# A change to a kernel

A Trainium2 kernel in raw Bass. Each change is traced through the code before it is run; then its result is given, and at the end why.

## The inputs

The reference program's inputs, by name, type and shape:

~~~text
L0_attn_x: float32 [2, 1024, 128]
L0_attn_ln_w: float32 [2, 128]
L0_attn_ln_b: float32 [2, 128]
L0_attn_in_proj_w: float32 [2, 644, 128]
L0_attn_conv_w: float32 [2, 384, 4]
L0_attn_conv_b: float32 [2, 384]
L0_attn_dt_bias: float32 [2, 4]
L0_attn_A_log: float32 [2, 4]
L0_attn_D: float32 [2, 4]
L0_attn_rms_w: float32 [2, 256]
L0_attn_out_proj_w: float32 [2, 128, 256]
L0_ffn_w_up: float32 [512, 128]
L0_ffn_w_down: float32 [128, 512]
L1_attn_Wr: float32 [1024, 128]
L1_attn_br: float32 [1024]
L1_attn_Wk: float32 [1024, 128]
L1_attn_bk: float32 [1024]
L1_attn_Wv: float32 [1024, 128]
L1_attn_bv: float32 [1024]
L1_attn_Wo: float32 [128, 1024]
L1_attn_bo: float32 [128]
L1_attn_time_decay: float32 [1024]
L1_attn_U: float32 [1024]
L1_ffn_gate_weight: float32 [16, 128]
L1_ffn_e_bias: float32 [16]
L1_ffn_gate_proj: float32 [16, 64, 128]
L1_ffn_up_proj: float32 [16, 64, 128]
L1_ffn_down_proj: float32 [16, 128, 64]
~~~

## The kernel

This version passes the check below. Parts that the changes do not touch are left out, as marked.

~~~python
import math
from contextlib import ExitStack
import numpy as np
import concourse.bass as bass
from concourse import mybir
F32 = mybir.dt.float32
F32R = mybir.dt.float32r
ACT = mybir.ActivationFunctionType
ALU = mybir.AluOpType
AX = mybir.AxisListType
P = 128
D = 128
NB = 2
T = 1024
TT = 512
NT = T // TT
NL = 2
DI = 256
DS = 64
NH = DI // DS
Q = 128
NC = TT // Q
DC = 4
LN_EPS = 1e-5
# ... lines 25 to 55 stand in the diff
        wout_in, wout = sb("m_wout_in", [P, 2, D]), sb("m_wout", [P, 2, D])
        par = sb("m_par", [P, N_IT, N_PAR])
        row = sb("m_row", [P, 2, N_IT, NH])
        arow = sb("m_arow", [P, N_IT, NH])
        again = sb("m_again", [P, N_IT + 1])
        eps = sb("m_eps", [P, 1])
        xc, sq, rstd, u = sb("m_xc", [P, TT]), sb("m_sq", [P, TT]), sb("m_rstd", [P, TT]), sb("m_u", [P, TT])
        acc = sb("m_acc", [P, 3, TT])
        raw, neg, l1p = sb("m_raw", [P, NC, NH]), sb("m_neg", [P, NC, NH]), sb("m_l1p", [P, NC, NH])
        two = lambda name, shape, dt=F32: [sb(f"m_{name}{b}", shape, dt) for b in range(NB)]
        pre = two("pre", [P, 3, DC - 1 + TT])
        xs, bt, ct, zs = two("xs", [P, 2, TT]), two("bt", [DS, TT]), two("ct", [DS, TT]), two("zs", [P, 2, TT])
        dt, a, decay, ddt = two("dt", [P, NC, NH]), two("a", [P, NC, NH]), two("decay", [P, 3, NC, NH]), two("ddt", [P, NC, NH])
        a_hi, a_lo = two("a_hi", [P, NC, NH], F32R), two("a_lo", [P, NC, NH], F32R)
        state, y = two("state", [DS, NH, DS]), two("y", [P, 2, TT])
        sq2, rstd2, o = sb("m_sq2", [P, 2, TT]), sb("m_rstd2", [P, TT]), sb("m_o", [P, TT])
        par2 = lambda name, shape, dt=F32: [sb(f"m_{name}{k}", shape, dt) for k in range(2)]
        st_hi, st_lo = par2("st_hi", [P, NH, Q], F32R), par2("st_lo", [P, NH, Q], F32R)
        L, gm, mt = par2("L", [P, NH, Q]), par2("gm", [P, Q]), par2("mt", [P, NH, Q])
        xdt, xdec, btok = par2("xdt", [P, NH, DS]), par2("xdec", [P, NH, DS]), par2("btok", [P, DS])
        yo, yt = par2("yo", [P, NH, DS]), par2("yt", [P, NH * DS])
        faded = sb("m_faded", [DS, NH, DS])
        bank = [ps(f"m_bank{k}", [P, TT]) for k in range(3)]
        p_diff = ps("m_pdiff", [P, NH, Q])
        p_gt = ps("m_pgt", [P, 512])
        p_y = ps("m_py", [P, 2, NH, DS])
        p_ds = ps("m_pds", [DS, NH * DS])
        p_yt = ps("m_pyt", [P, 2, 2, Q])
        p_g = p_gt[:, 0:Q]
        p_xtok = p_gt[:, Q:Q + NH * DS]
        p_btok = p_gt[:, Q + NH * DS:Q + NH * DS + DS]
        BANK = dict(mean=0, var=1, dt=2, x1=0, bc=1, x0=2, sums=0, z0=2, ms=0, out=1, z1=0)
        place = {n: bank[k][:, :] for n, k in BANK.items()}
        p_dt, p_sums = bank[BANK["dt"]][:, 0:NC * NH], bank[BANK["sums"]][:, 0:3 * NC * NH]
        PARTS = (("x1", DI + P, 1), ("bc", 2 * DI, 2), ("x0", DI, 0))
        s_const, s_x0, s_x, s_par, s_win, s_wout, s_eps, s_arow, s_prep, s_low = (sem("m_s_" + n) for n in (
            "const", "x0", "x", "par", "win", "wout", "eps", "arow", "prep", "low"))
        (mean_full, xc_ready, sq_ready, var_full, lnv_ready, rstd_ready, u1_ready, u_ready, dt_full, raw_ready, neg_ready,
         e_ready, l1p_ready, dt_ready, a_ready, ahi_ready, alo_ready, cum_full, decay_ready, ddt_ready, x_full, z0_full, z1_full,
         z0_read, z1_read, halo_ready, silu_done, y_ready, sq2_ready, ms_full, ms_read, rstd2_ready, out_full, o_ready,
         h_ready) = (sem("m_" + n) for n in (
            "mean_f xc_r sq_r var_f lnv_r rstd_r u1_r u_r dt_f raw_r neg_r e_r l1p_r dt_r a_r ahi_r alo_r cum_f decay_r "
            "ddt_r x_f z0_f z1_f z0_read z1_read halo_r silu_d y_r sq2_r ms_f ms_read rstd2_r out_f o_r h_r").split())
        x_read, conv_step = sem("m_x_read"), sem("m_conv_s")
        (steps_ready, diff_full, L_ready, gt_full, gt_free, gm_ready, mt_ready, y_full, ds_full, faded_ready, yo_ready,
         yt_ready, pyt_full) = (sem("m_" + n) for n in (
            "steps_r diff_f L_r gt_f gt_free gm_r mt_r y_f ds_f faded_r yo_r yt_r pyt_f").split())
        pyt_free = sem("m_pyt_free")
        state_ready = sem("m_state_r")
        n_const, n_x, N_PARS = 16 * len(c_dram), 16 * NB, 16 * 3
        def heads(x):
            return x.unsqueeze(2).broadcast_to([x.shape[0], NH, DS])
        def flat(x):
            return x.rearrange("p a n -> p (a n)")
        def pars(it, col):
            return flat(par[:, bass.ds(it, 1), col:col + 1])
        def tile_in(b, it):
            return XH[:, b, bass.ds(it * TT, TT)]
        def tile_out(b, it):
            return XH[:, b, bass.ds((it + NT) * TT, TT)]
# ... lines 116 to 126 left out
        sem.start(but=(s_const, s_x0, s_x, s_par, s_win, s_wout))
        block = ctx.enter_context(nc.Block())
        @block.sync
        def _(sp):
            sp.dma_start(XH[:, 0, 0:TT], x_dram[:, 0, 0:TT]).then_inc(s_x0, 16)
            for dst, src in c_dram:
                sp.dma_start(dst, src).then_inc(s_const, 16)
            for dst, src in ((par[:, :, :], par_d), (row[:, :, :, :], row_d), (again[:, :], again_d)):
                sp.dma_start(dst, src).then_inc(s_par, 16)
            sp.dma_start(win[:, :], win_d[0]).then_inc(s_win, 16)
            sp.dma_start(XH[:, 0, TT:T], x_dram[:, 0, TT:]).then_inc(s_x, 16)
            for b in range(1, NB):
                sp.dma_start(XH[:, b, 0:T], x_dram[:, b, :]).then_inc(s_x, 16)
            sp.dma_start(wout_in[:, :, :], wout_d[0]).then_inc(s_wout, 16)
            for dst, src in later:
                sp.dma_start(dst, src).then_inc(s_later, 16)
            with sp.Fori(1, N_IT) as it:
                sp.wait_ge(z1_full, START + NB * it)
                sp.dma_start(win[:, :], win_d[bass.ds(it, 1)].rearrange("a p n -> (a p) n")).then_inc(s_win, 16)
                sp.wait_ge(s_prep, START + it)
                sp.dma_start(wout_in[:, :, :], wout_d[bass.ds(it, 1)].rearrange("a p k n -> (a p) k n")).then_inc(s_wout, 16)
        @block.gpsimd
        def _(pool):
            mul = lambda out, x, w: nc.gpsimd.tensor_tensor(out, x, w, ALU.mult)
            def halves(m, b):
# ... lines 152 to 166 left out
            def fade(m, b, c):
                pool.wait_ge(state_ready, START + m * (NC + 1) + 1 + c)
                mul(faded[:, :, :], state[b][:, :, :], heads(decay[b][0:DS, 2, c, :])).then_inc(faded_ready, 1)
# ... lines 170 to 175 left out
            halves(0, 0)
# ... lines 177 to 179 left out
            def body(m, now, nxt, prv):
                b, g = now[0], m * NC
                for c in range(NC):
# ... lines 183 to 187 left out
                    if c >= NC - 2 and nxt:
                        if c == NC - 2:
                            halves(m + 1, nxt[0])
# ... lines 191 to 201 left out
        def _(pe):
# ... lines 203 to 211 left out
            def project(name, lo, full):
                mm(place[name], win[:, lo:lo + P], u[:, :], start=True, stop=True).then_inc(full, 1)
            def project_dt(m, b, it):
# ... lines 215 to 218 left out
                for c in range(NC):
                    last = mm(p_dt[:, c * NH:(c + 1) * NH], u[:, c * Q:(c + 1) * Q], win[:, 2 * DI + 2 * DS:],
# ... lines 221 to 233 left out
            def sums(m, b):
                pe.wait_ge(a_ready, START + m + 1)
                pe.wait_ge(x_read, START + 3 * m + 1)
                for k, w in enumerate((tri, low, ones)):
# ... lines 238 to 278 left out
            def project_out(m, b, it, bank_left):
# ... lines 280 to 282 left out
                for k in range(2):
                    last = mm(place["out"], wout[:, k, :], y[b][:, k, :], start=(k == 0), stop=(k == 1))
# ... lines 285 to 344 left out
        def _(act):
# ... lines 346 to 383 left out
            def decays(m, b):
                act.wait_ge(cum_full, START + m + 1)
                f(decay[b][:, :, :, :].rearrange("p k c h -> p (k c h)"), p_sums, ACT.Exp).then_inc(decay_ready, 1)
# ... lines 387 to 406 left out
            f(arow[:, :, :], row[:, 1, :, :], ACT.Exp).then_inc(s_arow, 1)
# ... lines 408 to 445 left out
        def _(dve):
# ... lines 447 to 456 left out
            def softplus_in(m, it):
                dve.wait_ge(dt_full, START + m + 1)
                v.tensor_tensor(raw[:, :, :], p_dt.rearrange("p (c h) -> p c h", h=NH),
                                row[:, 0, bass.ds(it, 1), :].broadcast_to([P, NC, NH]), ALU.add).then_inc(raw_ready, 1)
# ... lines 461 to 478 left out
            def halo(m, b, it):
                dve.wait_ge(conv_step, START + m * 9 + 9)
                v.tensor_scalar(pre[b][:, :, 0:DC - 1], pre[b][:, :, TT:], again[:, bass.ds(it + 1, 1)], None, ALU.mult)\
                    .then_inc(halo_ready, 1)
            def decays(m, b):
                dve.wait_ge(decay_ready, START + m + 1)
                v.tensor_tensor(ddt[b][:, :, :], decay[b][:, 1, :, :], dt[b][:, :, :], ALU.mult).then_inc(ddt_ready, 1)
            def clear_state(b, it):
                v.tensor_scalar(state[b][:, :, :], state[b][:, :, :], again[0:DS, bass.ds(it, 1)], None, ALU.mult)\
# ... lines 488 to 498 left out
            def chunk_back(g, b, c):
                k = c % 2
                dve.wait_ge(y_full, START + g + 1)
                v.tensor_tensor(yo[k][:, :, :], p_y[:, 1, :, :], heads(decay[b][:, 0, c, :]), ALU.mult).then_inc(yo_ready, 1)
# ... lines 503 to 520 left out
            def prepare_out(it):
                dve.wait_ge(out_full, START + it * NB)
                dve.wait_ge(s_wout, 16 * (it + 1))
                for k in range(2):
                    last = v.tensor_scalar(wout[:, k, :], wout_in[:, k, :], pars(it, C_RW + k), None, ALU.mult)
# ... lines 526 to 541 left out
            dve.wait_ge(s_arow, START + 1)
            v.tensor_scalar(arow[:, :, :], arow[:, :, :], -1.0, None, ALU.mult).then_inc(s_arow, 1)
            dve.wait_ge(s_arow, START + 2)
            softplus_out(0, 0, 0)
            for k in range(DC - 1):
                for j in range(3):
                    convolve(0, 0, 0, k, j)
            halo(0, 0, 0)
            decays(0, 0)
            clear_state(0, 0)
            chunk_front(0, 0, 0, 0)
            def body(m, now, nxt, prv):
                b, it = now
                g = m * NC
                if nxt:
                    centre(m + 1, *nxt)
                chunk_front(g + 1, m, b, 1)
                chunk_back(g, b, 0)
                if prv:
                    skip(m * 2 - 1, *prv, 1)
                if nxt:
                    scale(m + 1)
                chunk_front(g + 2, m, b, 2)
                if prv:
                    gate(m - 1, prv[0])
                chunk_back(g + 1, b, 1)
                if nxt:
                    softplus_in(m + 1, nxt[1])
                if nxt:
                    softplus_out(m + 1, *nxt)
                chunk_front(g + 3, m, b, 3)
                if nxt:
                    convolve(m + 1, *nxt, 0, 0)
                chunk_back(g + 2, b, 2)
                if nxt:
                    convolve(m + 1, *nxt, 0, 1)
                    convolve(m + 1, *nxt, 0, 2)
                skip(m * 2, b, it, 0)
                if nxt:
                    for k in range(1, DC - 1):
                        for j in range(3):
                            convolve(m + 1, *nxt, k, j)
                    halo(m + 1, *nxt)
                    decays(m + 1, nxt[0])
                chunk_back(g + 3, b, 3)
                if prv:
                    normed(m - 1)
                if b == 0:
                    prepare_out(it)
                if nxt:
                    clear_state(*nxt)
                    chunk_front(g + 4, m + 1, nxt[0], 0)
            def finish(m, prv):
                skip(m * 2 - 1, *prv, 1)
                gate(m - 1, prv[0])
                normed(m - 1)
            dve.wait_ge(s_x, n_x)
# ... lines 599 to 609 stand in the diff
        xn_hi, xn_lo = sb("f_xn_hi", [P, NTILE, TT], F32R), sb("f_xn_lo", [P, NTILE, TT], F32R)
        hid, hsq = sb("f_hid", [P, FB, TT]), sb("f_hsq", [P, FB, TT])
        hid_hi, hid_lo = sb("f_hid_hi", [P, FB, TT], F32R), sb("f_hid_lo", [P, FB, TT], F32R)
        o, sq2, r2, rstd2 = tile("o"), tile("sq2"), tile("r2"), tile("rstd2")
        up_t, down_t = sb("f_up_t", [P, FB * P], F32R), sb("f_down_t", [P, FB * P], F32R)
        asum, thr, nthr = sb("f_asum", [P, 2]), sb("f_thr", [P, 2]), sb("f_nthr", [P, 2])
        mneg = sb("f_mneg", [P, 2, FB * P])
        eps, tiny, guard = sb("f_eps", [P, 1]), sb("f_tiny", [P, 1]), sb("f_guard", [P, 1])
        p_back, p_down, p_ms = ps("f_pback", [P, TT]), ps("f_pdown", [P, TT]), ps("f_pms", [P, TT])
        p_up = [ps(f"f_pup{j}", [P, TT]) for j in range(FB)]
        p_front = p_up
        (s_eps, asum_ready, alpha_full, thr_ready, neg_ready, tern_ready, high_ready, sum_ready,
         mean_full, xc_ready, sq_ready, var_full, lv_ready, rstd_ready, x1_ready, lnv_ready, ratio_ready, root_ready,
         lroot_ready, r_ready, xn_ready,
         xnhi_ready, xnlo_ready, up_full, hid_ready, hsq_ready, hsq2_ready, hsum_ready, hi_ready, lo_ready, ms2_full, r2_step, r2_ready, down_full, o_ready,
         s2_ready, mean2_full, xc2_ready, sq2_ready, var2_full, lv2_ready, rstd2_ready, x2_ready) = (sem("f_" + n) for n in (
            "eps_r asum_r alpha_f thr_r neg_r tern_r high_r sum_r mean_f xc_r sq_r var_f lv_r rstd_r x1_r lnv_r ratio_r root_r lroot_r r_r xn_r "
            "xnhi_r xnlo_r up_f hid_r hsq_r hsq2_r hsum_r hi_r lo_r ms2_f r2_step r2_r down_f o_r s2_r mean2_f xc2_r sq2_r var2_f lv2_r rstd2_r "
            "x2_r").split())
        sem.start()
        block = ctx.enter_context(nc.Block())
        def of(x, i):
            return x[:, bass.ds(i, 1), :].rearrange("p a t -> p (a t)")
        def tiles(engine, body):
            body(0, True, False)
            with engine.Fori(1, NTILE - 1) as i:
                body(i, False, False)
            body(NTILE - 1, False, True)
        @block.gpsimd
        def _(pool):
            mul = lambda out, a, b: nc.gpsimd.tensor_tensor(out, a, b, ALU.mult)
            nc.gpsimd.memset(eps[:, :], LN_EPS)
            nc.gpsimd.memset(tiny[:, :], 1e-19)
            nc.gpsimd.memset(guard[:, :], 1e-8).then_inc(s_eps, 1)
            nc.gpsimd.memset(XP[:, :, 0:1], 0.0)
            nc.gpsimd.memset(XP[:, :, TT + 1:], 0.0)
            pool.wait_ge(s_weights, n_weights)
            for k, (w, hi, lo) in enumerate(split):
                nc.gpsimd.tensor_copy(hi, w).then_inc(high_ready, 1)
                pool.wait_ge(high_ready, START + k + 1)
                nc.gpsimd.tensor_tensor(lo, w, hi.bitcast(F32), ALU.subtract)
            pool.wait_ge(xn_ready, START + NTILE)
            def body(i, first, last):
                for j in range(FB // 2):
                    pool.wait_ge(hid_ready, START + i * FB + j + 1)
                    mul(hsq[:, j, :], hid[:, j, :], hid[:, j, :]).then_inc(hsq_ready, 1)
            tiles(pool, body)
        @block.tensor
        def _(pe):
            mm = nc.tensor.matmul
            def project_up(i, first):
                pe.wait_ge(xnlo_ready, START + i + 1)
                for j in range(FB):
                    if not first:
                        pe.wait_ge(hid_ready, START + (i - 1) * FB + j + 1)
                    w = up_t[:, j * P:(j + 1) * P]
                    mm(p_up[j][:, :], w, of(xn_hi, i), start=True, stop=False)
# ... lines 667 to 689 left out
            pe.wait_ge(s_weights, n_weights)
# ... lines 691 to 771 left out
        def _(dve):
# ... lines 773 to 799 left out
            def norm2(i):
                dve.wait_ge(rstd2_ready, START + i + 1)
                v.tensor_tensor(XP[:, bass.ds(i, 1), 1:TT + 1].rearrange("p a n -> p (a n)"), o[:, :], rstd2[:, :], ALU.mult)\
                    .then_inc(x2_ready, 1)
            for b in range(NB):
                v.tensor_tensor(x1[:, b * NT:(b + 1) * NT, :].rearrange("p a n -> p (a n)"), X[:, b, :], H[:, b, :], ALU.add)\
                    .then_inc(sum_ready, 1)
            dve.wait_ge(s_weights, n_weights)
            parts = ((up[:, :], up_t), (down[:, :, :].rearrange("p k n -> p (k n)"), down_t))
            for k, (w, _) in enumerate(parts):
                v.tensor_reduce(asum[:, k:k + 1], w, AX.X, ALU.add, apply_absolute_value=True).then_inc(asum_ready, 1)
            for i in range(NTILE):
                dve.wait_ge(mean_full, START + i + 1)
                v.tensor_tensor(of(x1, i), of(x1, i), p_front[i][:, :], ALU.subtract).then_inc(xc_ready, 1)
            dve.wait_ge(alpha_full, START + 1)
            v.tensor_scalar(thr[:, :], p_ms[:, 0:2], 0.5 / (D * FB * P), None, ALU.mult)
            v.tensor_scalar(nthr[:, :], p_ms[:, 0:2], -0.5 / (D * FB * P), None, ALU.mult).then_inc(thr_ready, 1)
            dve.wait_ge(thr_ready, START + 1)
            for k, (w, w_t) in enumerate(parts):
                v.tensor_scalar(mneg[:, k, :], w, nthr[:, k:k + 1], None, ALU.is_lt).then_inc(neg_ready, 1)
            for k, (w, w_t) in enumerate(parts):
                dve.wait_ge(neg_ready, START + k + 1)
                v.scalar_tensor_tensor(w_t[:, :], w, thr[:, k:k + 1], mneg[:, k, :], ALU.is_gt, ALU.subtract).then_inc(tern_ready, 1)
            for i in range(NTILE):
                dve.wait_ge(lnv_ready, START + i + 1)
                v.tensor_tensor(of(hsq, i), of(hsq, i), of(r, i), ALU.subtract).then_inc(ratio_ready, 1)
            for i in range(NTILE):
                dve.wait_ge(rstd_ready, START + i + 1)
                v.tensor_tensor(of(x1, i), of(x1, i), of(sq, i), ALU.mult).then_inc(x1_ready, 1)
            for i in range(NTILE):
                dve.wait_ge(r_ready, START + i + 1)
                dve.wait_ge(x1_ready, START + i + 1)
                v.tensor_tensor(of(r, i), of(x1, i), of(hsq, i), ALU.mult).then_inc(xn_ready, 1)
                dve.wait_ge(xn_ready, START + i + 1)
                v.tensor_scalar(of(xn_hi, i), of(r, i), 1.0, None, ALU.mult).then_inc(xnhi_ready, 1)
                dve.wait_ge(xnhi_ready, START + i + 1)
                v.tensor_tensor(of(xn_lo, i), of(r, i), of(xn_hi, i).bitcast(F32), ALU.subtract).then_inc(xnlo_ready, 1)
            def body(i, first, last):
                halve(i, 0)
                sum_squares(i)
                if not first:
                    centre2(i - 1)
                    square2(i - 1)
                for j in range(1, FB):
                    halve(i, j)
                if not first:
                    norm2(i - 1)
                out_scale(i)
            tiles(dve, body)
            centre2(NTILE - 1)
            square2(NTILE - 1)
            norm2(NTILE - 1)
            dve.wait_ge(x2_ready, START + NTILE)
            for b in range(NB):
                for t in range(1, NT):
                    before, behind = XP[:, b * NT + t - 1, :], XP[:, b * NT + t, :]
                    v.tensor_copy(before[:, TT + 1:], behind[:, 1:2])
                    v.tensor_copy(behind[:, 0:1], before[:, TT:TT + 1])
EPS = math.exp(-1 / 12)
EPS_RKV = (EPS / 2, EPS + 0.3 / 11, EPS)
NF = 8
# ... lines 861 to 872 stand in the diff
        neg_w = sb("w_neg_w", [P, NF])
        dec_hi, dec_lo = sb("w_dec_hi", [2, NF * P], F32R), sb("w_dec_lo", [2, NF * P], F32R)
        ubk, nbr = sb("w_ubk", [P, NF]), sb("w_nbr", [P, NF])
        eps, onec = sb("w_eps", [P, 1]), sb("w_one", [P, 1])
        RING = 4
        ring = lambda name, shape: [sb(f"w_{name}{k}", shape) for k in range(RING)]
        V, er, G = ring("V", [P, TT]), ring("er", [P, TT]), ring("G", [P, 4, TT])
        AB, O = ring("AB", [P, 2, TT]), ring("O", [P, TT])
        CS = ring("CS", [P, 2, 1 + TT])
        carry = sb("w_carry", [P, NF, 2])
        s, sq, r = (SCR[:, :, :].rearrange("p b t -> p (b t)")[:, k * TT:(k + 1) * TT] for k in range(3))
        pk = [ps(f"w_pk{k}", [P, TT]) for k in range(2)]
        pv = [ps(f"w_pv{k}", [P, TT]) for k in range(2)]
        pr = [ps(f"w_pr{k}", [P, TT]) for k in range(2)]
        pacc, pst = ps("w_pacc", [P, TT]), ps("w_pst", [P, TT])
        (s_eps, s_small, s_prep, mix1, mix_ready, k_full, k_read, kw_full, kw_read, v_full, v_read, r_full, er_read, clip_ready, er1_ready,
         ev_ready, cs_ready, ab_ready, dn_ready, ln_ready, rd_ready, o_ready, o_used, s_ready, mean_full, xc_ready,
         sq_ready, var_full, lv_ready, rstd_ready, x3_ready, halo, carry_ready, dec_ready) = [sem(f"w_s{i}_{n}") for i, n in enumerate(
             "eps small prep mix1 mix k_full k_read kw_full kw_read v_full v_read r_full er clip er1 ev cs ab dn ln rd o o_used "
             "s mean xc sq var lv rstd x3 halo carry dec".split())]
        sem.start()
        block = ctx.enter_context(nc.Block())
        xp = XP[:, :, :]
        xf = X[:, :, :].rearrange("p b t -> p (b t)")
        def tiles(engine, body):
            body(0, True, False)
            with engine.Fori(1, NTILE - 1) as i:
                body(i, False, False)
            body(NTILE - 1, False, True)
        def mix(i, j):
            if j == 0:
                return xf[:, bass.ds(i * TT, TT)]
            return mix_kv[:, bass.ds(i, 1), j - 1, :].rearrange("p a t -> p (a t)")
        @block.gpsimd
        def _(pool):
            nc.gpsimd.memset(eps[:, :], LN_EPS)
            nc.gpsimd.memset(onec[:, :], 1.0).then_inc(s_eps, 1)
            def body(i, first, last):
                for f in range(NF):
                    k, n = f % RING, i * NF + f
                    pool.wait_ge(cs_ready, START + n + 1)
                    if not (first and f < RING):
                        pool.wait_ge(o_ready, START + n - RING + 1)
                    nc.gpsimd.tensor_tensor(AB[k][:, :, :], CS[k][:, :, 0:TT], G[k][:, 2:4, :], ALU.add).then_inc(ab_ready, 1)
                    pool.wait_ge(ab_ready, START + n + 1)
                    pool.wait_ge(er1_ready, START + n + 1)
                    nc.gpsimd.tensor_tensor(er[k][:, :], AB[k][:, 1, :], er[k][:, :], ALU.mult).then_inc(dn_ready, 1)
            tiles(pool, body)
        @block.tensor
        def _(pe):
            mm = nc.tensor.matmul
            def project(f, n, first, x):
                k, fs = f % 2, slice(f * P, (f + 1) * P)
                old = not (first and f < 2)
                if old:
                    pe.wait_ge(kw_read, START + n - 1)
                mm(pk[k][:, :], wk[:, fs], x(1), start=True, stop=True).then_inc(k_full, 1)
                if old:
                    pe.wait_ge(v_read, START + n - 1)
                mm(pv[k][:, :], wv[:, fs], x(2), start=True, stop=True).then_inc(v_full, 1)
                if old:
                    pe.wait_ge(er_read, START + n - 1)
                mm(pr[k][:, :], wr[:, fs], x(0), start=True, stop=True).then_inc(r_full, 1)
# ... lines 936 to 940 left out
            def collect(f, n, tile):
                pe.wait_ge(o_ready, START + n + 1)
                if f == 0 and tile is not None:
                    pe.wait_ge(s_ready, START + tile)
                mm(pacc[:, :], wo[:, f, :], O[f % RING][:, :], start=(f == 0), stop=(f == NF - 1)).then_inc(o_used, 1)
# ... lines 946 to 953 left out
            pe.wait_ge(s_weights, n_weights)
# ... lines 955 to 980 left out
        def _(act):
            a = nc.scalar.activation
            def front(f, n, i, first):
# ... lines 984 to 990 left out
                a(V[k][:, :], pv[b][:, :], ACT.Identity, bias=par[:, f, BV:BV + 1]).then_inc(v_read, 1)
# ... lines 992 to 996 left out
                a(G[k][:, 1, :], pk[b][:, :], ACT.Exp, bias=later[:, f, bass.ds(i, 1)]).then_inc(kw_read, 1)
# ... lines 998 to 1003 left out
            def before(i):
                for j, e in enumerate(EPS_RKV):
# ... lines 1006 to 1039 left out
        def _(dve):
            v = nc.vector
            def blend(i):
                for j, e in enumerate(EPS_RKV):
# ... lines 1044 to 1048 left out
            def front(f, n, i, first):
# ... lines 1050 to 1058 left out
                v.tensor_tensor(CS[k][:, :, 0], carry[:, f, :], keep[:, bass.ds(i, 1)].broadcast_to([P, 2]), ALU.mult).then_inc(halo, 1)
# ... lines 1060 to 1075 left out
                if not (first and f < RING):
                    dve.wait_ge(o_used, START + n - RING + 1)
                v.tensor_tensor(O[k][:, :], AB[k][:, 0, :], er[k][:, :], ALU.mult).then_inc(o_ready, 1)
            def total(i):
                dve.wait_ge(o_used, START + (i + 1) * NF)
                dve.wait_ge(x3_ready, START + i)
                v.scalar_tensor_tensor(s[:, :], pacc[:, :], bo[:, :], xp[:, bass.ds(i, 1), 1:TT + 1].rearrange("p a t -> p (a t)"),
                                       ALU.add, ALU.add).then_inc(s_ready, 1)
            def centre(i):
                dve.wait_ge(mean_full, START + i + 1)
                v.tensor_tensor(s[:, :], s[:, :], pst[:, :], ALU.subtract).then_inc(xc_ready, 1)
            def scale(i):
                dve.wait_ge(rstd_ready, START + i + 1)
                v.tensor_tensor(xf[:, bass.ds(i * TT, TT)], s[:, :], r[:, :], ALU.mult).then_inc(x3_ready, 1)
            dve.wait_ge(s_weights, n_weights)
            v.tensor_scalar(neg_w[:, :], par[:, :, DECAY], 0.0, -1.0, ALU.max, ALU.mult).then_inc(dec_ready, 1)
            v.tensor_tensor(ubk[:, :], par[:, :, U_], par[:, :, BK], ALU.add)
            v.tensor_scalar(nbr[:, :], par[:, :, BR], -1.0, None, ALU.mult)
            v.memset(carry[:, :, :], 0.0)
            dve.wait_ge(dec_ready, START + 1)
            v.tensor_tensor(later[:, :, :], neg_w[:, :].unsqueeze(2).broadcast_to([P, NF, NTILE]),
                            behind[:, :].unsqueeze(1).broadcast_to([P, NF, NTILE]), ALU.mult).then_inc(s_small, 1)
            blend(0)
            v.tensor_scalar(decay[0:1, :], decay[0:1, :], 0.0, -1.0, ALU.max, ALU.mult).then_inc(dec_ready, 1)
            v.tensor_copy(t_in[:, :], t_rem[:, :])
            dve.wait_ge(dec_ready, START + 2)
            v.tensor_copy(dec_hi[:, :], decay[:, :]).then_inc(dec_ready, 1)
            dve.wait_ge(dec_ready, START + 3)
            v.tensor_tensor(dec_lo[:, :], decay[:, :], dec_hi[:, :].bitcast(F32), ALU.subtract).then_inc(s_prep, 1)
            dve.wait_ge(s_small, START + 1)
            dve.wait_ge(s_eps, START + 1)
            def body(i, first, last):
                for f in range(NF):
                    n = i * NF + f
                    front(f, n, i, first)
                    if f >= 2:
                        back(f - 2, n - 2, first)
                    elif not first:
                        back(f - 2 + NF, n - 2, False)
                    if not first:
                        if f == 2:
                            total(i - 1)
                        if f == 4:
                            centre(i - 1)
                        if f == 7:
                            scale(i - 1)
                    if f == 5 and not last:
                        blend(i + 1)
            tiles(dve, body)
            for f in range(NF - 2, NF):
                back(f, (NTILE - 1) * NF + f, False)
            total(NTILE - 1)
            centre(NTILE - 1)
            scale(NTILE - 1)
NE, NG, I = 16, 4, 64
NPR = NE * I // P
# ... lines 1132 to 1142 stand in the diff
        logit = [sb(f"e_logit{k}", [NE, TT]) for k in range(2)]
        comb_f, comb_t = sb("e_comb_f", [NE, TT]), sb("e_comb_t", [P, NTILE * TT], F32R)
        tok = lambda name, *n: sb(f"e_{name}", [P, NTILE * NC, *n])
        ex, sc, sfc = tok("ex", NE), tok("sc", NE), tok("sfc", NE)
        mx, mn = tok("mx", NE // 2), tok("mn", NE // 2)
        t1, t2, t3, gs = tok("t1", NG), tok("t2", NG), tok("t3", NG), tok("gs", NG)
        ggt, geq, gcnt, masked = tok("ggt", NG, NG), tok("geq", NG, NG), tok("gcnt", NG), tok("masked", NE)
        top8, above, n_above, equal, count, chosen = (tok("top8", 8), tok("above", NE), tok("n_above"), tok("equal", NE),
                                                      tok("count", NE), tok("chosen", NE))
        comb_now = sb("e_comb_now", [P, NC, NE])
        w, den, rden, comb = tok("w", NE), tok("den"), tok("rden"), tok("comb", NE)
        RING = 4
        ring = lambda name, dt=F32: [sb(f"e_{name}{k}", [P, TT], dt) for k in range(RING)]
        sg, gu, av, av_hi, av_lo = ring("sg"), ring("gu"), ring("av"), ring("av_hi", F32R), ring("av_lo", F32R)
        s, sq, r = sb("e_s", [P, TT]), sb("e_sq", [P, TT]), sb("e_r", [P, TT])
        pg = [ps(f"e_pg{k}", [P, TT]) for k in range(2)]
        pu = [ps(f"e_pu{k}", [P, TT]) for k in range(2)]
        pc, py, pm, pl = ps("e_pc", [P, TT]), ps("e_py", [P, TT]), ps("e_pm", [P, TT]), ps("e_pl", [P, TT])
        (s_eps, x_hi_ready, x_lo_ready, sel_ready, comb0, chain, lg_full, lg_ready, lt_full, ex_ready, all_ready, comb_ready, ct_full,
         cf_ready, chi_ready, ct_ready, g_full, g_read, u_full, c_full, gu_ready, av_ready, hi_ready, lo_ready, y_step, s_ready,
         mean_full, xc_ready, sq_ready, var_full, lv_ready, rstd_ready, out_ready, s_out) = [
             sem(f"e_s{i}_{n}") for i, n in enumerate(
                 "eps x_hi x_lo sel comb0 chain lg_f lg lt_f ex all comb ct_f cf chi ct g_f g_r u_f c_f gu av hi lo y s mean xc sq "
                 "var lv rstd out store".split())]
        sem.start(but=(s_out,))
        block = ctx.enter_context(nc.Block())
        xf, of = X[:, :, :].rearrange("p b t -> p (b t)"), OUT[:, :, :].rearrange("p b t -> p (b t)")
        def tiles(engine, body):
            body(0, True, False)
            with engine.Fori(1, NTILE - 1) as i:
                body(i, False, False)
            body(NTILE - 1, False, True)
        @block.sync
        def _(sp):
            with sp.Fori(0, NTILE) as i:
                sp.wait_ge(out_ready, START + i + 1)
                sp.dma_start(out_dram[:, bass.ds(i * TT, TT)], of[:, bass.ds(i * TT, TT)]).then_inc(s_out, 16)
            sp.wait_ge(s_out, 16 * NTILE)
        @block.gpsimd
        def _(pool):
            nc.gpsimd.memset(eps[:, :], LN_EPS).then_inc(s_eps, 1)
            with pool.Fori(0, NTILE) as i:
                t = bass.ds(i * TT, TT)
                pool.wait_ge(x_hi_ready, START + i + 1)
                nc.gpsimd.tensor_tensor(x_lo[:, t], xf[:, t], x_hi[:, t].bitcast(F32), ALU.subtract).then_inc(x_lo_ready, 1)
            def body(i, first, last):
                for j in range(NPR):
                    k, n = j % RING, i * NPR + j
                    pool.wait_ge(hi_ready, START + n + 1)
                    if not (first and j < RING):
                        pool.wait_ge(y_step, START + n - RING + 1)
                    nc.gpsimd.tensor_tensor(av_lo[k][:, :], av[k][:, :], av_hi[k][:, :].bitcast(F32), ALU.subtract)\
                        .then_inc(lo_ready, 1)
            tiles(pool, body)
        @block.tensor
        def _(pe):
# ... lines 1199 to 1220 left out
            def collect(j, n, i):
                pe.wait_ge(lo_ready, START + n + 1)
                if j == 0 and i is not None:
# ... lines 1224 to 1227 left out
            def logits(i):
                mm((pl, py)[i % 2][0:NE, :], gw[:, :], xf[:, i * TT:(i + 1) * TT], start=True, stop=True).then_inc(lg_full, 1)
# ... lines 1230 to 1246 left out
            pe.wait_ge(s_weights, n_weights)
# ... lines 1248 to 1284 left out
        def _(act):
# ... lines 1286 to 1333 left out
            act.wait_ge(s_weights, n_weights)
            act.wait_ge(comb0, START + 2)
            a(sel2[0:NE, :], sel[:, :], ACT.Copy)
            a(sel2[LO:LO + NE, :], sel[:, :], ACT.Copy).then_inc(sel_ready, 1)
# ... lines 1338 to 1362 left out
        def _(dve):
# ... lines 1364 to 1366 left out
            def route(group, lo, hi):
# ... lines 1368 to 1381 left out
                step(v.tensor_tensor(sfc, sc, ebias[:, :].unsqueeze(1).broadcast_to([P, k, NE]), ALU.add))
# ... lines 1383 to 1402 left out
                before = below[:, :, :].unsqueeze(1).broadcast_to([P, k, NG, NG])
# ... lines 1404 to 1411 left out
                step(v.tensor_reduce(gcnt, ggt, AX.X, ALU.add))
# ... lines 1413 to 1426 left out
                step(v.tensor_reduce(n_above, above, AX.X, ALU.add))
# ... lines 1428 to 1431 left out
                step(v.tensor_tensor_scan(flat(count), inner[:, 0:k * NE], flat(equal), 0.0, ALU.mult, ALU.add))
# ... lines 1433 to 1441 left out
                step(v.tensor_reduce(den, w, AX.X, ALU.add))
# ... lines 1443 to 1475 left out
            def scale(i):
                dve.wait_ge(rstd_ready, START + i + 1)
                v.tensor_tensor(of[:, bass.ds(i * TT, TT)], s[:, :], r[:, :], ALU.mult).then_inc(out_ready, 1)
            v.memset(comb_t[:, :].bitcast(F32), 0.0).then_inc(comb0, 1)
            v.memset(sel2[:, :].bitcast(F32), 0.0).then_inc(comb0, 1)
            dve.wait_ge(s_weights, n_weights)
            for _ in route(0, 0, 1):
                pass
            choose(0, True)
            gate(0, 0)
            low_weights(0)
            def body(i, first, last):
                steps = route(1, 1, NTILE) if first else iter(())
                for j in range(NPR):
                    n = i * NPR + j
                    weigh(j, n, first)
                    for _ in range(2):
                        next(steps, None)
                    if j < NPR - 1:
                        gate(j + 1, n + 1)
                    elif not last:
                        gate(0, n + 1)
                    if j < NPR - 1:
                        for _ in range(3):
                            next(steps, None)
                    if not first:
                        if j == 1:
                            total(i - 1)
                        if j == 2:
                            centre(i - 1)
                        if j == 4:
                            scale(i - 1)
                    if not last and j == (NPR - 1 if first else 4):
                        for _ in steps:
                            pass
                        choose(i + 1, False)
                    if not last and j == (NPR - 1 if first else 6):
                        low_weights(i + 1)
            tiles(dve, body)
            total(NTILE - 1)
            centre(NTILE - 1)
            scale(NTILE - 1)
def constants():
    i = np.arange(P)
    le, gt = i[:, None] <= i[None, :], i[:, None] > i[None, :]
    parts = [le, gt, np.ones((P, P)), np.eye(P), np.full((P, P), 1 / D), np.full((P, P), 1 / DI)]
    return np.stack(parts, 1).astype(np.float32)
def program(nc, d):
    with ExitStack() as ctx:
        def sb(name, shape, dt=F32, scope=ctx):
            return scope.enter_context(nc.sbuf_tensor(name, shape, dt))
        full = lambda x: x[tuple(slice(None) for _ in x.shape)]
        XP = sb("XP", [P, NTILE, TP])
        C = sb("C", [P, 6, P])
        cst = tuple(C[:, k, :] for k in range(6))
        late = ["wr", "wk", "wv", "wo", "decay", "t_rem", "w_par", "bo", "keep", "behind", "gw", "ebias", "sel", "inner", "below"]
# ... lines 1532 to 1552 stand in the diff
    z = {k: np.asarray(v) for k, v in inputs.items()}
    f = np.ascontiguousarray
    feat = lambda x: f(x.reshape(-1, P).T)
    blocks = lambda w: f(w.T.reshape(-1, P, w.shape[0]).transpose(1, 0, 2))
    its = lambda x: np.repeat(x, NT, axis=0)
    per = lambda x: x.reshape(NL, -1, P).transpose(0, 2, 1)
    arrays = {
        "x": feat(z["L0_attn_x"]).reshape(P, NB, T),
        "win": its(f(z["L0_attn_in_proj_w"].transpose(0, 2, 1))),
        "wout": its(f(z["L0_attn_out_proj_w"].transpose(0, 2, 1).reshape(NL, 2, P, D).transpose(0, 2, 1, 3))),
        "par": f(its(np.concatenate([
            per(z["L0_attn_ln_w"]), per(z["L0_attn_ln_b"]),
            z["L0_attn_conv_w"].reshape(NL, 3, P, DC).transpose(0, 2, 1, 3).reshape(NL, P, 3 * DC),
            per(z["L0_attn_conv_b"]), per(np.repeat(z["L0_attn_D"], DS, axis=1)), per(z["L0_attn_rms_w"])], 2)).transpose(1, 0, 2)),
        "row": f(np.broadcast_to(its(np.stack([z["L0_attn_dt_bias"], z["L0_attn_A_log"]], 1)).transpose(1, 0, 2), (P, 2, N_IT, NH))),
        "again": f(np.broadcast_to(np.arange(N_IT + 1) % NT > 0, (P, N_IT + 1)).astype(np.float32)),
        "cst": constants(),
        "f_up": f(z["L0_ffn_w_up"].T), "f_down": blocks(z["L0_ffn_w_down"]),
        "wr": f(z["L1_attn_Wr"].T), "wk": f(z["L1_attn_Wk"].T), "wv": f(z["L1_attn_Wv"].T), "wo": blocks(z["L1_attn_Wo"]),
        "decay": f(np.stack([z["L1_attn_time_decay"], z["L1_attn_bk"]])),
        "t_rem": np.stack([TT - 1 - np.arange(TT), np.ones(TT)]).astype(np.float32),
        "w_par": f(np.stack([z["L1_attn_U"], z["L1_attn_bk"], z["L1_attn_br"], z["L1_attn_bv"],
                             z["L1_attn_time_decay"]], -1).reshape(NF, P, 5).transpose(1, 0, 2)),
        "bo": f(z["L1_attn_bo"][:, None]),
        "keep": f(np.broadcast_to(np.arange(NTILE) % NT > 0, (P, NTILE)).astype(np.float32)),
        "behind": f(np.broadcast_to(T - TT * (np.arange(NTILE) % NT + 1), (P, NTILE)).astype(np.float32)),
        "gw": f(z["L1_ffn_gate_weight"].T), "ebias": f(np.broadcast_to(z["L1_ffn_e_bias"], (P, NE))),
        "gp": f(z["L1_ffn_gate_proj"].reshape(NE * I, D).T), "eup": f(z["L1_ffn_up_proj"].reshape(NE * I, D).T),
        "dp": f(z["L1_ffn_down_proj"].transpose(0, 2, 1).reshape(NPR, P, D).transpose(1, 0, 2)),
        "sel": f(np.repeat(np.eye(NE), I, axis=1).astype(np.float32)),
        "inner": f(np.broadcast_to(np.arange(NTILE * NC * NE) % NE > 0, (P, NTILE * NC * NE)).astype(np.float32)),
        "below": f(np.broadcast_to(np.arange(NG)[:, None] > np.arange(NG)[None, :], (P, NG, NG)).astype(np.float32)),
    }
    nc = bacc.Bacc("TRN2", target_bir_lowering=False, num_devices=1)
    d = {n: nc.dram_tensor(f"in_{n}", a.shape, mybir.dt.from_np(a.dtype), kind="ExternalInput").ap() for n, a in arrays.items()}
    d["out"] = nc.dram_tensor("out_y", (P, NB * T), F32, kind="ExternalOutput").ap()
    program(nc, d)
    r = run_bass_kernel_spmd(nc, [{f"in_{n}": a for n, a in arrays.items()}], core_ids=[0])
    y = np.asarray(r.results[0]["out_y"])
    return f(y.T.reshape(NB, T, D))
~~~

## The check

Each version is built for the chip and then run in the instruction-level simulator with its race detector on. The run must end, and the outputs must be finite and agree with the reference within bounds. A version can fail by a data race, a semaphore race, a deadlock, NaN or inf, wrong values, a read of memory that it has not written, or a refusal by the build. The simulator fills memory that was never written with NaN and refuses most reads of bytes that still belong to an earlier tile.

## Change 1, to the kernel above

~~~diff
--- before.py
+++ after.py
@@ -25,31 +25,28 @@
 START = 1
 N_IT = NL * NT
 C_LNW, C_LNB, C_CW, C_CB, C_D, C_RW, N_PAR = 0, 1, 2, 14, 17, 19, 21
-def tensors(nc, ctx):
-    sems = []
-    def give_back():
-        nc.clear_and_free_semaphores(sems)
-        nc.all_engine_barrier()
-    ctx.callback(give_back)
+def tensors(nc, ctx, sems):
+    mine = []
     def sb(name, shape, dt=F32):
         return ctx.enter_context(nc.sbuf_tensor(name, shape, dt))
     def ps(name, shape, dt=F32):
         return ctx.enter_context(nc.psum_tensor(name, shape, dt))
     def sem(name):
-        sems.append(nc.alloc_semaphore(name=name))
-        return sems[-1]
+        mine.append(nc.alloc_semaphore(name=name))
+        sems.append(mine[-1])
+        return mine[-1]
     def start(but=()):
         engines = (nc.vector, nc.scalar, nc.tensor, nc.gpsimd, nc.sync)
-        for i, s in enumerate(x for x in sems if not any(x is y for y in but)):
+        for i, s in enumerate(x for x in mine if not any(x is y for y in but)):
             engines[i % len(engines)].sem_inc(s, START)
         nc.all_engine_barrier()
     sem.start = start
     return sb, ps, sem
 def lag(n, k):
     return max(n - k, 0) if isinstance(n, int) else n - k
-def mamba(nc, XH, cst, x_dram, win_d, wout_d, par_d, row_d, again_d, c_dram, later=(), s_later=None):
+def mamba(nc, sems, XH, cst, x_dram, win_d, wout_d, par_d, row_d, again_d, c_dram, later=(), s_later=None):
     with ExitStack() as ctx:
-        sb, ps, sem = tensors(nc, ctx)
+        sb, ps, sem = tensors(nc, ctx, sems)
         tri, low, ones, ident, mean_w, rms_w = cst
         low_r = sb("m_low_r", [P, P], F32R)
         win = sb("m_win", [P, 2 * DI + 2 * DS + NH])
@@ -599,11 +596,11 @@
             tiles(dve, body, finish)
 FB = 512 // P
 NTILE = NB * NT
-def ffn(nc, X, H, XP, cst, wts):
+def ffn(nc, sems, X, H, XP, cst, wts):
     _, _, ones, _, mean_w, rms_w = cst
     up, down, split, s_weights, n_weights = wts
     with ExitStack() as ctx:
-        sb, ps, sem = tensors(nc, ctx)
+        sb, ps, sem = tensors(nc, ctx, sems)
         tile = lambda name, dt=F32: sb(f"f_{name}", [P, TT], dt)
         x1 = sb("f_x1", [P, NTILE, TT])
         sq, r = sb("f_sq", [P, NTILE, TT]), sb("f_r", [P, NTILE, TT])
@@ -861,12 +858,12 @@
 E_LO, E_HI = float(np.exp(np.float32(-20))), float(np.exp(np.float32(10)))
 BIG = 2.0 ** 39
 TP = TT + 2
-def wkv(nc, X, XP, SCR, cst, wts):
+def wkv(nc, sems, X, XP, SCR, cst, wts):
     mean_w = cst[4]
     wr, wk, wv, wo, decay, t_rem, par, bo, keep, behind, s_weights, n_weights = wts
     U_, BK, BR, BV, DECAY = range(5)
     with ExitStack() as ctx:
-        sb, ps, sem = tensors(nc, ctx)
+        sb, ps, sem = tensors(nc, ctx, sems)
         mix_kv = sb("w_mix_kv", [P, NTILE, 2, TT])
         t_in = sb("w_t_in", [2, TT], F32R)
         later = sb("w_later", [P, NF, NTILE])
@@ -1132,11 +1129,11 @@
 GE = NE // NG
 TOP_K, TOP_G = 4, 2
 LO = 64
-def moe(nc, X, OUT, cst, wts, out_dram):
+def moe(nc, sems, X, OUT, cst, wts, out_dram):
     ident, mean_w = cst[3:5]
     gw, ebias, (gp_hi, gp_lo), (up_hi, up_lo), (dp_hi, dp_lo), sel, inner, below, s_weights, n_weights = wts
     with ExitStack() as ctx:
-        sb, ps, sem = tensors(nc, ctx)
+        sb, ps, sem = tensors(nc, ctx, sems)
         eps = sb("e_eps", [P, 1])
         x_hi, x_lo = sb("e_x_hi", [P, NTILE * TT], F32R), sb("e_x_lo", [P, NTILE * TT], F32R)
         sel2 = sb("e_sel2", [P, NE * I], F32R)
@@ -1532,21 +1529,26 @@
         split = ["gp", "eup", "dp"]
         W = {n: sb("W_" + n, list(d[n].shape)) for n in late}
         halves = {n: (sb(f"W_{n}_hi", list(d[n].shape), F32R), sb(f"W_{n}_lo", list(d[n].shape), F32R)) for n in split}
+        sems = []
         s_weights = ctx.enter_context(nc.semaphore("s_weights"))
         with ExitStack() as early:
             XH = sb("XH", [P, NB, (1 + NL) * T], scope=early)
             for n in ["f_up", "f_down"] + split:
                 W[n] = sb("W_" + n, list(d[n].shape), scope=early)
             n_weights = 16 * len(W)
-            mamba(nc, XH, cst, d["x"], d["win"], d["wout"], d["par"], d["row"], d["again"], [(C[:, :, :], d["cst"])],
+            mamba(nc, sems, XH, cst, d["x"], d["win"], d["wout"], d["par"], d["row"], d["again"], [(C[:, :, :], d["cst"])],
                   [(full(w), d[n]) for n, w in W.items()], s_weights)
-            ffn(nc, XH[:, :, 0:T], XH[:, :, NL * T:], XP, cst,
+            ffn(nc, sems, XH[:, :, 0:T], XH[:, :, NL * T:], XP, cst,
                 (W["f_up"], W["f_down"], [(full(W[n]), *map(full, halves[n])) for n in split], s_weights, n_weights))
+        nc.clear_and_free_semaphores(sems)
+        nc.all_engine_barrier()
+        sems = []
         X, H = sb("X", [P, NB, T]), sb("H", [P, NB, T])
-        wkv(nc, X, XP, H, cst, tuple(W[n] for n in ("wr", "wk", "wv", "wo", "decay", "t_rem", "w_par", "bo", "keep", "behind"))
+        wkv(nc, sems, X, XP, H, cst, tuple(W[n] for n in ("wr", "wk", "wv", "wo", "decay", "t_rem", "w_par", "bo", "keep", "behind"))
             + (s_weights, n_weights))
-        moe(nc, X, H, cst, (W["gw"], W["ebias"], *(halves[n] for n in split), W["sel"], W["inner"], W["below"], s_weights, n_weights),
+        moe(nc, sems, X, H, cst, (W["gw"], W["ebias"], *(halves[n] for n in split), W["sel"], W["inner"], W["below"], s_weights, n_weights),
             d["out"])
+        nc.clear_and_free_semaphores(sems)
 def kernel(**inputs):
     from concourse import bacc
     from concourse.bass_utils import run_bass_kernel_spmd
~~~

### Trace

1. The diff, hunk by hunk.
 - `tensors` loses `give_back`, the per-phase callback that ran `clear_and_free_semaphores(sems)` and a barrier. It gains a `sems` parameter; a new local list `mine` feeds `start`.
 - `mamba`, `ffn`, `wkv` and `moe` each gain `sems` as second parameter and pass it to `tensors`.
 - `program` makes one list for mamba and ffn, clears and frees it with a barrier after `early` closes, makes a second list for wkv and moe, and clears that at the end with no barrier.
 - No buffer, bank, shape or index changes.

2. Call signatures. `mamba(nc, sems, XH, cst, d["x"], d["win"], d["wout"], d["par"], d["row"], d["again"], [...], [...], s_weights)` matches `mamba(nc, sems, XH, cst, x_dram, win_d, wout_d, par_d, row_d, again_d, c_dram, later, s_later)` position by position. `ffn(nc, sems, X, H, XP, cst, wts)` gets two XH slices, XP, `cst` and the tuple. `wkv(nc, sems, X, XP, H, ...)` puts H in `SCR`, as before. `moe` gets X, H as OUT, `cst`, the tuple and `d["out"]`. All line up.

3. Does `start` raise a semaphore twice, now that the shared list spans two phases? `start` enumerates `mine`, not `sems`. In ffn, `mine` holds only `f_` semaphores, so mamba's are not raised again. For mamba the filter removes `s_const, s_x0, s_x, s_par, s_win, s_wout`, and the round robin over the five engines gives the same assignment as before. Each ffn semaphore goes from 0 to START = 1. The wait `START + i + 1` at i = 0 is then 2, which needs one real increment, as before.

4. Are ffn's semaphores at zero when `start` adds 1? Formerly ffn could take numbers that mamba had used and the callback had cleared. Now mamba's numbers stay allocated, so ffn must receive others. Those have not been used in this kernel, the same state in which mamba receives its own in both versions. A stale mamba count cannot reach an ffn wait, because the numbers are disjoint.

5. How many are live at once? Mamba: 10 in the first tuple; 35 in the second (19 names to `decay_r`, then 16); `x_read` and `conv_step`, 2; 13 from `steps_ready` to `pyt_full`; `pyt_free` and `state_ready`, 2. That is 62. Ffn: 21 names to `xn_r`, 21 more to `rstd2_r`, then `x2_r`: 43. The two phases hold 105, plus `s_weights`, 106, besides whatever blocks and barriers use. Wkv has 23 + 11 = 34 and moe has 34, so 68 plus `s_weights` is 69. The Trainium skill's overview page gives 256 hardware semaphores per NeuronCore, so 106 fits that figure. How many of the 256 the runtime and builder withhold is not stated. The peak rises from 63 to 106, the one resource that grows here.

6. Name collisions while two phases' semaphores are live: prefixes are `m_` and `f_`, then `w_s{i}_` and `e_s{i}_`. Repeated stems such as `mean_f` differ in prefix; none collide.

7. The removed barrier between mamba and ffn. Formerly: end of mamba's block, clear, barrier, ffn's increments, barrier in `start`. Now: end of mamba's block, ffn's increments, then `nc.all_engine_barrier()` inside `start`. Could an early ffn instruction meet a late mamba access? Ffn's SBUF and PSUM tensors reuse space mamba released, for example `f_x1` or `f_pback`. Every ffn instruction is inside its block, which comes after `sem.start()`, so every engine passes that barrier first. DVE's opening `v.tensor_tensor(x1..., X[:, b, :], H[:, b, :], ALU.add)` reads XH after that barrier as well. The only instructions ahead of it are `sem_inc` on fresh numbers, which touch no memory and no number mamba waits on.

8. The same place between wkv and moe. Wkv ends with `scale(NTILE - 1)`, a DVE write of `xf`; moe's Pool reads `xf` for `x_lo` and PE reads it for `logits`. Moe's `start` barrier again stands between. The `e_` semaphores are allocated while the `w_` ones are held, so they are disjoint. The scratch in H used by wkv and later written by moe as OUT has the same fence.

9. Can the mid-kernel clear race with a wait or an increment? Mamba's waits are now cleared a whole phase later, behind ffn's start barrier, which is more order than before. Ffn's are cleared right after its block closes, the same position as the old callback, which ran last on leaving the ExitStack. DMA increments of `s_win` and `s_wout`: the last ones, for it = N_IT - 1 = 3, bring each to 16 * 4 = 64; DVE's printed wait `s_wout, 16 * (it + 1)` at it = 3 covers the full count. The corresponding `s_win` wait is not printed, but nothing moved it, and its clear only moved later.

10. Reuse after the clear. `clear_and_free_semaphores(sems)`, then `all_engine_barrier()`, then `sems = []`, then wkv allocates and its `start` increments. The barrier keeps an engine from raising a recycled number before it is cleared. Rebinding to a fresh list means the final clear does not free mamba's and ffn's numbers a second time.

11. `early` now closes before the clear rather than after it. Closing gives back XH and the early weights. X and H take space after the clear, and wkv's first access to them is behind the mid barrier and its start barrier. Reads by ffn of `W["f_up"]` or the split weights cannot be overtaken.

12. The last clear has no barrier after it. What follows? Only leaving `ctx`, which releases SBUF and `s_weights`. No later `sem_inc` or allocation exists to meet a cleared number. Moe's waits precede its block end, and SP waits for `16 * NTILE` on `s_out` before that, so the output stores have landed. The clear sits where the old callback's clear sat.

13. Weighing. The arithmetic is untouched, so wrong values or NaN would need an ordering loss, and none appears. The riskiest new arrangement is ffn's reuse of mamba's memory without the clear-and-barrier pair; the `nc.all_engine_barrier()` in `start` closes it. What remains open is whether 106 simultaneous semaphores plus the builder's own fit the allocatable number; a refusal by the build would be the first failure if not. The stated 256 speaks for a pass.

Verdict before the run: it passes the check (chance of passing: 80 in 100).

### Result

The version passed the check.

## Why change 1 passed

A near version failed with a semaphore race:

~~~text
SemaphoreRace: DVE (I-3385) waits for semaphore $171 f_mean_f >= 2, which can be met by Pool (I-2964) (incremented it to 1), PE (I-3046) (incremented it to 2) and also by PE (I-3046) (incremented it to 2), PE (I-3048) (incremented it to 3), PE (I-3050) (incremented it to 4), PE (I-3052) (incremented it to 5): on hardware the wait may pass after either.
~~~

From that version to this one:

~~~diff
--- before.py
+++ after.py
@@ -40,4 +40,5 @@
         for i, s in enumerate(x for x in mine if not any(x is y for y in but)):
             engines[i % len(engines)].sem_inc(s, START)
+        nc.all_engine_barrier()
     sem.start = start
     return sb, ps, sem
~~~

With `give_back` gone, the only barrier call printed between mamba's block and ffn's, and between wkv's and moe's, is the `nc.all_engine_barrier()` at the end of `start`. That line, with numbers that stay allocated, keeps the version right.

`start` deals the increments round the engines: `engines[i % len(engines)].sem_inc(s, START)`. `f_mean_f` has index 8 in ffn's `mine`, and 8 % 5 = 3 is `nc.gpsimd`. Every wait on it assumes Pool's 1 is already there, so DVE's `mean_full, START + i + 1` at i = 0, a wait for 2, should be met by PE's first increment.

The near version lacks just that barrier. Its message names this pair: Pool (I-2964) to 1 and PE (I-3046) to 2, or PE (I-3046), (I-3048) and later ones reaching 2 or beyond. Pool's initial increment was not ordered before PE's later ones, such as I-3048, and these are not ordered after DVE's wait (I-3385) either, so different increments can meet it. The rule is that an increment which the wait did not count, and which could help to meet it in place of one that it counted, must be ordered after the wait or after the increments that it counted; the message shows a case ordered after neither; the Trainium skill's overview says that engines run in parallel and synchronize only through semaphores.

The shared lists add a second safeguard: ffn and moe get numbers disjoint from their predecessors', and recycling after ffn is fenced by the clear followed by `nc.all_engine_barrier()`.

On a chip. No chip run of this version is shown, and a pass in the simulator leaves that open.

The trace in hindsight. The forecast was right. Step 7 decided it, placing every ffn block instruction after the barrier in `start`; steps 4 and 10 closed number reuse. The counts hold: 62 and 43 give 105, or 106 with `s_weights`; 34 and 34 give 68, or 69.

Steps 7 and 13 value the barrier for memory reuse. The near run shows its other duty, which the trace did not spell out: ordering the START increments before the first waits.

Step 9 rested partly on the left-out `s_win` wait, and steps 9 and 12 take the end of a block as finished work, which no printed line shows. The pass settles the doubt of step 5, since the build accepted the semaphores, and the clears for the checker only.

To carry over. When per-phase clears and barriers are merged or removed, check that a barrier still separates initial semaphore increments dealt to several engines from the first wait that counts on them, or that every increment which this wait does not count is otherwise ordered after the wait or after those it counts, and that live phases hold disjoint numbers within the 256 on the core, of which some are reserved.
